# A change to a kernel

A Trainium2 kernel in Tile for eight cores. Each change is traced through the code before it is run; then its result is given, and at the end why.

## The inputs

From the reference program:

~~~python
kernel_name = 'mk_macaron_d2_jaxref_r8_d865b0'
~~~

The reference program's inputs, by name, type and shape, before any split over the cores:

~~~text
L0_attn_x: bfloat16 [8, 256, 128]
L0_attn_Wq: bfloat16 [128, 128]
L0_attn_Wk: bfloat16 [128, 128]
L0_attn_Wv: bfloat16 [128, 128]
L0_attn_Wo: bfloat16 [128, 128]
L0_attn_Wbeta: bfloat16 [16, 128]
L0_attn_rms_weight: bfloat16 [128]
L0_ffn_gate_w: bfloat16 [8, 128]
L0_ffn_gate_b: bfloat16 [8]
L0_ffn_w1: bfloat16 [8, 128, 512]
L0_ffn_b1: bfloat16 [8, 512]
L0_ffn_w2: bfloat16 [8, 512, 128]
L0_ffn_b2: bfloat16 [8, 128]
L1_attn_w_qkv: bfloat16 [128, 384]
L1_attn_w_out: bfloat16 [128, 128]
L1_attn_b_out: bfloat16 [128]
L1_attn_gamma: bfloat16 [128]
L1_attn_beta: bfloat16 [128]
L1_ffn_Wg: bfloat16 [128, 8]
L1_ffn_W1: bfloat16 [8, 128, 256]
L1_ffn_W2: bfloat16 [8, 256, 128]
~~~

## The kernel

This version passes the check below. Parts that the changes do not touch are left out, as marked.

~~~python
import ml_dtypes
import numpy as np
from concourse import bass, mybir
F32 = mybir.dt.float32
BF = mybir.dt.bfloat16
A = mybir.AluOpType
AF = mybir.ActivationFunctionType
AX = mybir.AxisListType
NC8 = [list(range(8))]
def input_shard_spec():
    return {"L0_attn_x": (("core_a", "core_b", "hbm"), None, None)}
def kernel(tc, ins, outs):
    nc = tc.nc
    V, S, G, PE = nc.vector, nc.scalar, nc.gpsimd, nc.tensor
    cand = np.array([-1, -2, -3, -4, -6, -8, -11, -14, -18, -22, -27, -32, -38, -44, -50, -58], dtype=np.float64)
    t0 = np.tile((2.0 ** cand[::-1]), 8).astype(np.float32)
    tab = np.zeros((128, 20), np.float64)
    tab[:, 0] = t0
    edges = np.concatenate([[0.0], 2.0 ** cand[::-1], [1.0]])
    c1 = np.tile(np.arange(1, 17), 8)
    for r in range(1, 6):
        tab[:, 3 + r] = c1 * 16.0 ** -r
# ... lines 23 to 31 left out
    maskd_c = np.tile(np.kron(-np.eye(8), np.ones((8, 1))), (2, 1))
# ... lines 33 to 42 left out
    with ExitStack() as st:
# ... lines 44 to 47 left out
        py = st.enter_context(tc.psum_pool(name="py", bufs=1))
        pm = st.enter_context(tc.psum_pool(name="pm", bufs=1))
        dp = st.enter_context(tc.tile_pool(name="dram", bufs=1, space=bass.MemoryType.DRAM))
        def ct(shape, dt, name):
            return cp.tile(shape, dt, name=name)
# ... lines 53 to 70 left out
        for q in range(4):
# ... lines 72 to 74 left out
            if q == 0:
                nc.sync.dma_start(out=b2[:], in_=ins["L0_ffn_b2"][:, :])
        wraw = ct([128, 4, 128], BF, "wraw")
        for i, n in enumerate(["Wq", "Wk", "Wv", "Wo"]):
            nc.sync.dma_start(out=wraw[:, i, :], in_=ins["L0_attn_" + n][:, :])
        wbr = ct([16, 128], BF, "wbr")
        nc.sync.dma_start(out=wbr[:], in_=ins["L0_attn_Wbeta"][:, :])
        rmsw = ct([32, 4], BF, "rmsw")
        nc.gpsimd.dma_start(out=rmsw[:], in_=ins["L0_attn_rms_weight"][:].rearrange("(g p) -> p g", p=32))
# ... lines 84 to 86 left out
        Wg = ct([128, 8], BF, "Wg")
        nc.sync.dma_start(out=Wg[:], in_=ins["L1_ffn_Wg"][:, :])
        wqkv = ct([128, 16, 24], BF, "wqkv")
        nc.sync.dma_start(out=wqkv[:], in_=ins["L1_attn_w_qkv"][:, :].rearrange("d (n c) -> d n c", n=16))
        wout = ct([128, 128], BF, "wout")
        nc.sync.dma_start(out=wout[:], in_=ins["L1_attn_w_out"][:, :])
        def bc(name, key):
            r = ct([128, 128], BF, name)
            nc.gpsimd.dma_start(out=r[:], in_=ins[key][:].partition_broadcast(128))
            return r
        bout = bc("bout", "L1_attn_b_out")
        gam = bc("gam", "L1_attn_gamma")
        bet = bc("bet", "L1_attn_beta")
        ident = ct([128, 128], BF, "ident")
        V.tensor_copy(ident[:], identf)
        blkb = ct([128, 128], BF, "blkb")
        trib = ct([128, 128], BF, "trib")
        ones = ct([128, 128], F32, "ones")
        V.memset(ones[:], 1.0)
        cnt = [0]
        def mt(shape, dt=F32, tag="m"):
            cnt[0] += 1
            return pm.tile(shape, dt, name=f"pm{cnt[0]}", tag=tag)
        def at(shape, dt, tag):
            cnt[0] += 1
            return cur[0].tile(shape, dt, name=f"a_{tag}_{cnt[0]}", tag="a_" + tag)
        def hps(shape, dt):
            cnt[0] += 1
            return ph.tile(shape, dt, name=f"hx{cnt[0]}", tag="h")
        def pyt(i, shape, dt):
            cnt[0] += 1
            return py.tile(shape, dt, name=f"pyx{cnt[0]}", offset=2048 * i)
        def py2(shape, dt, tag):
            cnt[0] += 1
            k_ = py2i[0] % 2
            py2i[0] += 1
            return py.tile(shape, dt, name=f"pz{cnt[0]}", offset=4096 * k_)
        py2i = [0]
        cur = [None]
        def wt(shape, dt, tag):
            cnt[0] += 1
            return wp.tile(shape, dt, name=f"{tag}_{cnt[0]}", tag=tag)
        gwT = ct([128, 8], F32, "gwT")
        p = mt([128, 8], BF)
        PE.transpose(p[:], gwr[:], ident[:8, :8])
        V.tensor_copy(gwT[:], p[:])
        b1T = ct([128, 32], F32, "b1T")
        p = mt([128, 32], BF)
        PE.transpose(p[:], b1r[:], ident[:32, :32])
        V.tensor_copy(b1T[:], p[:])
        x = ct([128, 2, 128], F32, "x")
        V.tensor_copy(x[:], xin[:])
        eps5 = ct([128, 1], F32, "eps5")
        V.memset(eps5[:], 1e-5)
        eps6 = ct([128, 1], F32, "eps6")
        V.memset(eps6[:], 1e-6 * 2.0 ** -40)
        def rsqrt(dst, src, eps):
            if eps is None:
                S.activation(out=dst, in_=src, func=AF.Ln)
            else:
                S.activation(out=dst, in_=src, func=AF.Ln, bias=eps5[:, 0:1])
            S.activation(out=dst, in_=dst, func=AF.Exp, scale=-0.5)
        def stats(src):
            mv, rs = [], []
            for T in range(2):
                stt = wt([128, 6], F32, f"bnst{T}")
                m_ = wt([128, 2], F32, f"bnmv{T}")
                V.bn_stats(out=stt[:], in_=src[:, T, :])
                V.bn_aggr(out=m_[:], in_=stt[:])
                mv.append(m_)
            for T in range(2):
                r_ = wt([128, 1], F32, f"bnrs{T}")
                S.activation(out=r_[:], in_=mv[T][:, 1:2], func=AF.Ln, bias=eps5[:, 0:1])
                rs.append(r_)
            for T in range(2):
                S.activation(out=rs[T][:], in_=rs[T][:], func=AF.Exp, scale=-0.5)
            return mv, rs
        wz = ct([128, 512], BF, "wz")
        V.memset(wz[:], 1.0)
        def warm_pe(n):
            if n:
                p = mt([128, 512], F32)
                for _ in range(n):
                    PE.matmul(p[:], lhsT=wz[:, 0:128], rhs=wz[:], start=True, stop=True)
        def ln_T(src, want_f32=True, warm=0):
            xn = wt([128, 2, 128], F32, "xn")
            mv, rs = stats(src)
            warm_pe(warm)
            ps = []
            for T in range(2):
                V.tensor_scalar(out=xn[:, T, :], in0=src[:, T, :], scalar1=mv[T][:, 0:1], scalar2=rs[T][:, 0:1],
                                op0=A.subtract, op1=A.mult)
                p = hps([128, 128], F32)
                PE.transpose(p[:], xn[:, T, :], identf)
                ps.append(p)
            xT = wt([128, 256], BF, "xT")
            if not want_f32:
                V.tensor_copy(xT[:, 0:128], ps[0][:])
                S.copy(xT[:, 128:256], ps[1][:])
                return xn, xT, None
            xTf = wt([128, 256], F32, "xTf")
            V.tensor_copy(xTf[:, 0:128], ps[0][:])
            S.copy(xTf[:, 128:256], ps[1][:])
            V.tensor_copy(xT[:, 128:256], ps[1][:])
            S.copy(xT[:, 0:128], ps[0][:])
            return xn, xT, xTf
        def logits(xTf, gT):
            lp = mt([128, 2, 8], F32)
            for T in range(2):
                PE.matmul(lp[:, T, :], lhsT=xTf[:, T * 128:(T + 1) * 128], rhs=gT[:], start=True, stop=True)
            return lp
        def softmax(lg, extra=None):
            s8 = wt([128, 2, 8], F32, "s8")
            ls = wt([128, 2, 8], F32, "ls")
            sm = wt([128, 2], F32, "sm")
            ex = wt([128, 2, 8], F32, "ex")
            rc = wt([128, 2], F32, "rc")
            for T in range(2):
                V.max(out=s8[:, T, :], in_=lg[:, T, :])
            V.tensor_tensor(out=ls[:], in0=lg[:], in1=s8[:, :, 0:1].broadcast_to([128, 2, 8]), op=A.subtract)
            S.activation(out=ex[:], in_=ls[:], func=AF.Exp)
            if extra:
                extra(s8)
            V.tensor_reduce(out=sm[:], in_=ex[:], axis=AX.X, op=A.add)
            V.reciprocal(rc[:], sm[:])
            return s8, ex, rc
        def hid_mm(xT, Wa, e, c2, bank=None):
            cnt[0] += 1
            hp = hps([128, 2, 256], F32) if bank is None else mt([128, 2, 256], F32) if bank < 0 else pyt(bank, [128, 2, 256], F32)
            for i in range(2):
                c = c2 * 2 + i
                PE.matmul(hp[:, i, :], lhsT=Wa[:, e, c * 128:(c + 1) * 128], rhs=xT[:], start=True, stop=True)
            return hp
        def hid_act(hp, e, c2, bias, k):
            cnt[0] += 1
            hs = w2p.tile([128, 2, 256], BF, name=f"hs{cnt[0]}", tag="hs")
# ... lines 223 to 232 left out
        def ffn0(warm, hook=None):
            xn, xT, xTf = ln_T(x, warm=warm)
            lp = logits(xTf, gwT)
            bk = lambda k: (None, None, None, 2, 3)[k % 5]
            hp = {k: hid_mm(xT, w1, k // 2, k % 2, bk(k)) for k in range(5)}
            hs = {0: hid_act(hp[0], 0, 0, b1T, 0)}
            lg = wt([128, 2, 8], F32, "lg")
            V.tensor_tensor(out=lg[:], in0=lp[:], in1=gb[:].unsqueeze(1).broadcast_to([128, 2, 8]), op=A.add)
            mk = wt([128, 2, 8], F32, "mk")
            g = wt([128, 2, 8], F32, "g")
            def extra(s8):
                V.tensor_tensor(out=mk[:], in0=lg[:], in1=s8[:, :, 1:2].broadcast_to([128, 2, 8]), op=A.is_ge)
                hs[1] = hid_act(hp[1], 0, 1, b1T, 1)
            s8, ex, rc = softmax(lg, extra)
            V.tensor_tensor(out=mk[:], in0=mk[:], in1=ex[:], op=A.mult)
            V.scalar_tensor_tensor(out=g[:], in0=mk[:], scalar=0.5, in1=rc[:].unsqueeze(2).broadcast_to([128, 2, 8]), op0=A.mult, op1=A.mult)
            for k in range(2, 5):
                hs[k] = hid_act(hp[k], k // 2, k % 2, b1T, k)
            for e in range(8):
                y = pyt(e % 2, [128, 2, 128], F32)
                for T in range(2):
                    for c in range(4):
                        PE.matmul(y[:, T, :], lhsT=hs[2 * e + c // 2][:, c % 2, T * 128:(T + 1) * 128], rhs=w2[:, e, c, :],
                                  start=(c == 0), stop=(c == 3))
                for T in range(2):
                    V.scalar_tensor_tensor(out=x[:, T, :], in0=y[:, T, :], scalar=g[:, T, e:e + 1],
                                           in1=x[:, T, :], op0=A.mult, op1=A.add)
                for k in (2 * e + 5, 2 * e + 6):
                    if k < 16:
                        hp[k] = hid_mm(xT, w1, k // 2, k % 2, bk(k))
                        hs[k] = hid_act(hp[k], k // 2, k % 2, b1T, k)
                if e == 2:
                    gT = wt([8, 256], BF, "gT")
                    p = mt([8, 256], F32)
                    for T in range(2):
                        PE.transpose(p[:, T * 128:(T + 1) * 128], g[:, T, :], identf)
                    V.tensor_copy(gT[:], p[:])
                if e == 5:
                    bp = mt([128, 2, 128], F32)
                    for T in range(2):
                        PE.matmul(bp[:, T, :], lhsT=gT[:, T * 128:(T + 1) * 128], rhs=b2[:], start=True, stop=True)
                    V.tensor_tensor(out=x[:], in0=x[:], in1=bp[:], op=A.add)
                if e == 5 and hook:
                    hook()
        def ffn1(dst):
            xn, xT, xTf = ln_T(x, warm=8)
            lp = logits(xTf, WgT)
            hp = {e: hid_mm(xT, W1, e, 0, 2 if e == 3 else None) for e in range(4)}
            s8, ex, rc = softmax(lp)
            wrm = pyt(1, [128, 512], F32)
            def dummies(n):
                for _ in range(n):
                    PE.matmul(wrm[:], lhsT=wz[:, 0:128], rhs=wz[:], start=True, stop=True)
            dummies(2)
            prep = wt([128, 2, 8, 16], F32, "prep")
            rcb = rc[:].unsqueeze(2).broadcast_to([128, 2, 8])
            for T in range(2):
                V.tensor_tensor(out=prep[:, T], in0=ex[:, T].unsqueeze(2).broadcast_to([128, 8, 16]),
                                in1=rc[:, T:T + 1].unsqueeze(2).broadcast_to([128, 8, 16]), op=A.mult)
            cnt[0] += 1
            mine = cur[0].tile([128, 256], F32, name=f"mine{cnt[0]}", tag=f"mine{cnt[0]}")
            every = cur[0].tile([128, 8, 256], F32, name=f"every{cnt[0]}", tag=f"every{cnt[0]}")
            for T in range(2):
                p = mt([128, 128], F32) if T else pyt(3, [128, 128], F32)
                PE.transpose(p[:], prep[:, T].rearrange("p a b -> p (a b)"), identf)
                V.tensor_copy(mine[:, T * 128:T * 128 + 128], p[:])
            dummies(2)
            with tc.collective(replica_groups=NC8, shared_outs=[every[:]], sems=1) as cc:
                (recv,) = cc.sems
                cc.remote_dma_broadcast_einops(every[:], mine[:], remote_sem=recv, repeat="R p f -> S p R f")
                cc.wait_inc(recv, 16, acquire=[every[:]])
            pr = wt([128, 2, 8], F32, "pr")
            V.tensor_tensor(out=pr[:], in0=ex[:], in1=rcb, op=A.mult)
            prs = wt([128, 2, 8], F32, "prs")
            V.tensor_scalar(out=prs[:], in0=pr[:], scalar1=float(2.0 ** 60), scalar2=None, op0=A.mult)
            prh = wt([128, 2, 8], F32, "prh")
            V.tensor_scalar(out=prh[:], in0=pr[:], scalar1=0.5, scalar2=None, op0=A.mult)
            ysb = at([128, 8, 2, 128], BF, "ysb")
            hs = {e: hid_act(hp[e], e, 0, None, 0) for e in range(4)}
            ys = []
            for e in range(8):
                if e % 2 == 0:
                    y = pyt(e // 2, [128, 2, 2, 128], F32)
                    ys.append(y)
                if e + 4 < 8:
                    hp[e + 4] = hid_mm(xT, W1, e + 4, 0, -1 if e == 0 else None)
                    hs[e + 4] = hid_act(hp[e + 4], e + 4, 0, None, 0)
                for T in range(2):
                    for c in range(2):
                        PE.matmul(y[:, e % 2, T, :], lhsT=hs[e][:, c, T * 128:(T + 1) * 128], rhs=W2[:, e, c, :],
                                  start=(c == 0), stop=(c == 1))
                if e in (1, 3):
                    V.tensor_copy(ysb[:, e - 1:e + 1], y[:])
            NV = 1072
            NA = 2048 - NV
            ev = every[:].rearrange("p a b -> p (a b)")
            ge = at([128, NV], BF, "ge")
            ga = at([128, NA], BF, "ga")
            tD = tA = tabs[:, 0:1]
            rrs = []
            for rnd in range(6):
                cn = wt([128, 1], F32, f"cn{rnd % 2}")
                ca = wt([128, 1], F32, f"ca{rnd % 2}")
                S.activation(out=ga[:], in_=ev[:, NV:], func=AF.Sign, scale=-1.0, bias=tA, accum_out=ca[:])
                if rnd in (1, 2):
                    S.copy(ysb[:, 2 * rnd + 2:2 * rnd + 4], ys[rnd + 1][:])
                warm_pe(4)
                V.tensor_scalar(out=ge[:], in0=ev[:, :NV], scalar1=tD, scalar2=NA / 2.0 - 255.5,
                                op0=A.is_ge, op1=A.add, accum_out=cn[:])
                rr = wt([128, 1], BF if 0 < rnd < 5 else F32, f"rr{rnd}")
                if 0 < rnd < 5:
                    pd, pa = pyt(rnd % 2, [128, 1], F32), hps([128, 1], F32)
                    for t_ in (pd, pa):
                        PE.matmul(t_[:], lhsT=identf, rhs=B_[:, rnd:rnd + 1], start=True, stop=False, skip_group_check=True)
                        for q in range(1, rnd):
                            PE.matmul(t_[:], lhsT=bls[q - 1][:], rhs=rrs[q][:], start=False, stop=False, skip_group_check=True)
                V.scalar_tensor_tensor(out=rr[:], in0=ca[:], scalar=0.5, in1=cn[:], op0=A.mult, op1=A.is_le)
                rrs.append(rr)
                if rnd == 0:
                    rf = wt([128, 2], F32, "rf")
                    V.tensor_scalar(out=rf[:], in0=tabs[:, 2:4], scalar1=rr[:, 0:1], scalar2=None, op0=A.mult)
                    cpn = pyt(0, [128, 2], F32)
                    PE.matmul(cpn[:], lhsT=blks, rhs=rf[:], start=True, stop=True)
                    w_ = wt([128, 1], BF, "w_")
                    V.tensor_scalar(out=w_[:], in0=cpn[:, 1:2], scalar1=float(2.0 ** -58), scalar2=None, op0=A.add)
                    lo0 = wt([128, 1], F32, "lo0")
                    V.tensor_copy(lo0[:], cpn[:, 0:1])
                    thr1 = wt([128, 1], F32, "thr1")
                    V.scalar_tensor_tensor(out=thr1[:], in0=tabs[:, 4:5], scalar=w_[:, 0:1], in1=lo0[:], op0=A.mult, op1=A.add)
                    tD = tA = thr1[:, 0:1]
                    w32 = wt([128, 1], F32, "w32")
                    G.tensor_copy(w32[:], w_[:])
                    bls = [wt([128, 128], BF, f"bls{q}") for q in range(4)]
                    B_ = wt([128, 5], F32, "B_")
                    ds = wt([128, 2], F32, "ds")
                    for q in range(4):
                        G.tensor_scalar(out=bls[q][:], in0=blkb[:], scalar1=w32[:, 0:1], scalar2=16.0 ** -(q + 1), op0=A.mult, op1=A.mult)
                        if q == 0:
                            G.tensor_scalar(out=B_[:], in0=tabs[:, 4:9], scalar1=w32[:, 0:1], scalar2=lo0[:, 0:1], op0=A.mult, op1=A.add)
                        if q == 1:
                            G.tensor_scalar(out=ds[:], in0=tabs[:, 9:11], scalar1=w32[:, 0:1], scalar2=None, op0=A.mult)
                elif rnd < 5:
                    for t_ in (pd, pa):
                        PE.matmul(t_[:], lhsT=bls[rnd - 1][:], rhs=rr[:], start=False, stop=True, skip_group_check=True)
                    tS = wt([128, 1], F32, f"tS{rnd % 2}")
                    S.copy(tS[:], pa[:])
                    tD, tA = pd[:, 0:1], tS[:, 0:1]
                else:
                    lo16 = wt([128, 1], F32, "lo16")
                    S.activation(out=lo16[:], in_=tA, func=AF.Identity, scale=1.0 / 16.0, bias=ds[:, 1:2])
                    S.preload_act_table_set("natural_log_exp_and_others")
            V.scalar_tensor_tensor(out=lo16[:], in0=rr[:], scalar=ds[:, 0:1], in1=lo16[:], op0=A.mult, op1=A.add)
            lob = wt([128, 8], F32, "lob")
            V.tensor_scalar(out=lob[:], in0=picks, scalar1=lo16[:, 0:1], scalar2=None, op0=A.mult)
            tp = mt([128, 8], F32)
            PE.matmul(tp[:], lhsT=ones[:], rhs=lob[:], start=True, stop=True)
            f = wt([128, 2, 8], F32, "f")
            V.tensor_tensor(out=f[:], in0=pr[:], in1=tp[:].unsqueeze(1).broadcast_to([128, 2, 8]), op=A.is_ge)
            V.scalar_tensor_tensor(out=f[:], in0=f[:], scalar=float(2.0 ** -100), in1=prs[:], op0=A.max, op1=A.mult)
            mx = wt([128, 2], F32, "mx")
            V.tensor_reduce(out=mx[:], in_=f[:], axis=AX.X, op=A.max)
            g = wt([128, 2, 8], F32, "g")
            for T in range(2):
                V.scalar_tensor_tensor(out=g[:, T, :], in0=f[:, T, :], scalar=mx[:, T:T + 1], in1=prh[:, T, :], op0=A.is_ge, op1=A.mult)
            dg = at([128, 2, 8, 128], BF, "dg")
            for T in range(2):
                yo = mt([128, 128], F32) if T else hps([128, 128], F32)
                for e in range(8):
                    if e == 6 or (e == 7 and T == 0):
                        G.tensor_tensor(out=dg[:, T, e], in0=ident[:], in1=g[:, T, e:e + 1].broadcast_to([128, 128]), op=A.mult)
                    elif e in (2, 5, 7):
                        S.activation(out=dg[:, T, e], in_=ident[:], func=AF.Copy, scale=g[:, T, e:e + 1])
                    else:
                        V.tensor_scalar(out=dg[:, T, e], in0=ident[:], scalar1=g[:, T, e:e + 1], scalar2=None, op0=A.mult)
                    PE.matmul(yo[:], lhsT=dg[:, T, e], rhs=ysb[:, e, T, :], start=(e == 0), stop=(e == 7))
                if T == 0:
                    yo0 = yo
            V.tensor_tensor(out=dst[:, 0], in0=x[:, 0], in1=yo0[:], op=A.add)
            V.tensor_tensor(out=dst[:, 1], in0=x[:, 1], in1=yo[:], op=A.add)
        def silu_from(ps, out):
            th = wt([128, 2, 128], F32, "th")
            S.activation(out=th[:], in_=ps, func=AF.Exp, scale=-1.0)
            V.tensor_scalar(out=th[:], in0=th[:], scalar1=1.0, scalar2=None, op0=A.add)
            V.reciprocal(th[:], th[:])
            V.tensor_tensor(out=out, in0=th[:], in1=ps, op=A.mult)
        def attn0():
            xn, xT, _ = ln_T(x, False)
            xTb = xT[:].rearrange("p (a j t) -> p t a j", a=2, t=4)
            zp = [pyt(hh, [128, 4, 128], F32) for hh in range(2)]
            for t in range(8):
                for g in range(4):
                    PE.matmul(zp[t // 4][32 * g:32 * g + 32, t % 4, 0:100], lhsT=xTb[:, t // 2, t % 2], rhs=Wcat[:, g, :],
                              start=True, stop=True, tile_position=(0, 32 * g))
            H = [slice(0, 4), slice(4, 8)]
            ek = at([128, 8, 36], F32, "ek")
            sgk = at([128, 8, 36], F32, "sgk")
            sgv = at([128, 8, 32], F32, "sgv")
            zq = at([128, 8, 32], F32, "zq")
            sbt = at([128, 8, 4], F32, "sbt")
# ... lines 432 to 467 left out
            for s_ in range(7):
                n_ = 7 - s_
                o_ = off[s_]
                V.tensor_copy(kgt[:, :, o_:o_ + n_], kb[:, :, s_ + 1:8])
                (S.copy if s_ < 5 else V.tensor_copy)(kgs[:, :, o_:o_ + n_], kb[:, :, s_:s_ + 1].broadcast_to([128, 32, n_]))
            K = at([128, 8, 4, 8], F32, "K")
            V.tensor_tensor(out=K[:], in0=kv4, in1=nr[:].unsqueeze(3).broadcast_to([128, 8, 4, 8]), op=A.mult)
            Vv = at([128, 8, 4, 8], F32, "Vv")
            for hh in range(2):
                V.tensor_tensor(out=Vv[:, H[hh]].rearrange("p t n h -> p t (n h)"), in0=sgv[:, H[hh]], in1=zp[hh][:, :, 68:100], op=A.mult)
                S.copy(zq[:, H[hh]], zp[hh][:, :, 36:68])
            BK = at([128, 8, 4, 8], F32, "BK")
            G.tensor_tensor(out=BK[:], in0=K[:], in1=sgk[:, :, 32:36].unsqueeze(3).broadcast_to([128, 8, 4, 8]), op=A.mult)
            R = at([128, 8, 4, 8], F32, "R")
            S.copy(R[:], Vv[:])
            z1 = at([128, 7, 4, 8], F32, "z1")
            z2 = at([128, 7, 4, 8], F32, "z2")
# ... lines 485 to 497 left out
            KT = [at([128, 8, 128], BF, f"KT{i}") for i in range(2)]
            for i, src in enumerate((kgt, kgs)):
                p = hps([128, 8, 128], BF)
                for h in range(8):
                    PE.transpose(p[:, h, :], src[:, 4 * h:4 * h + 4, :].rearrange("p n r -> p (n r)"), ident[:])
                S.copy(KT[i][:], p[:])
            Stf = at([128, 4, 32, 64], BF, "Csb")[:].rearrange("p g j c -> p (g j c)")[:, 0:24 * 128].rearrange("p (i x) -> p i x", x=128)
            def st_chunk(q):
                i0, i1 = 8 * q, min(8 * q + 8, 28)
                p = pyt(q, [128, 8, 128], BF)
                for i in range(i0, i1):
                    PE.transpose(p[:, i - i0, :], Sm[:, i].rearrange("p n c -> p (n c)"), ident[:])
                if q < 3:
                    S.copy(Stf[:, i0:i1], p[:])
                for nl in range(4):
                    o_ = 32 * nl
# ... lines 514 to 516 left out
                    else:
                        S.copy(dst, p[o_:o_ + 32, 0:i1 - i0])
            GtT = Gt[:].rearrange("p n r -> p r n")
            for s_ in range(1, 7):
# ... lines 521 to 537 left out
            def rep_bk(ts):
                for t in ts:
                    S.copy(BKr[:, t], BK[:, t].unsqueeze(3).broadcast_to([128, 4, 8, 8]))
            rep_bk(range(4))
            Qh = at([128, 8, 4, 8], BF, "Qh")
# ... lines 543 to 549 left out
            for h in range(1, 8):
                S.copy(Qh[:, h, :, 0:h], Qh[:, 0:h, :, h].rearrange("p h n -> p n h"))
            QT = at([32, 8, 128], BF, "QT")
            p = hps([32, 8, 128], BF)
            for h in range(8):
                PE.transpose(p[:, h, :], Qh[:, h].rearrange("p n d -> p (n d)"), ident[:])
            S.copy(QT[:], p[:])
            KK = at([128, 8, 8, 128], BF, "KK")
            for h in range(8):
# ... lines 559 to 562 left out
            def c_chunk(q):
                jc, gh = q // 2, q % 2
                cp = pyt(q % 4, [128, 2, 4, 64], F32)
                for gl in range(2):
                    for jl in range(4):
                        x_ = (2 * gh + gl) * 32 + jc * 4 + jl
                        PE.matmul(cp[:, gl, jl, :], lhsT=St[:, :, x_], rhs=KKv[:, :, x_], start=True, stop=True)
                (S.copy if q % 2 == 0 or q < 5 else V.tensor_copy)(Csb[:, 2 * gh:2 * gh + 2, jc * 4:jc * 4 + 4, :], cp[:])
            Qx = at([128, 4, 8, 32, 2], BF, "Qx")
            QTv = QT[:].rearrange("p h (a b j) -> p b h a j", a=2, b=2)
            for nl in range(4):
                p = hps([128, 16, 32], F32)
                for b_ in range(2):
                    PE.matmul(p[64 * b_:64 * b_ + 64], lhsT=rq_t[:, nl, :], rhs=QTv[:, b_], start=True, stop=True, tile_position=(0, 64 * b_))
                S.copy(Qx[:, nl].rearrange("p h j a -> p h a j"), p[:].rearrange("p (h a) j -> p h a j", a=2))
            rep_bk(range(4, 8))
            Rb = at([128, 8, 4, 8], BF, "Rb")
            S.copy(Rb[:], R[:])
            SQc = [at([128, 8, 4, 8, 8], BF, f"SQ{i}") for i in range(2)]
            def build_sq(jc, ds, eng=V):
                for d in ds:
                    o_ = SQc[jc % 2][:, d].rearrange("p n h j -> p (n h) j")
                    i_ = Qx[:].rearrange("p n h j a -> p (n h) (j a)")[:, :, jc * 8:jc * 8 + 8]
                    if eng is S:
                        S.activation(out=o_, in_=i_, func=AF.Copy, scale=maskd[:, d:d + 1])
                    else:
                        V.tensor_scalar(out=o_, in0=i_, scalar1=maskd[:, d:d + 1], scalar2=None, op0=A.mult)
# ... lines 590 to 608 left out
            SEQ = {2: (0,), 6: (1,), 8: (2,), 14: (4,), 15: (5,), 18: (6,), 19: (7,)}
            SEQ[22] = (8,)
            def q_act(j):
                for i in SEQ.get(j, ()):
                    q_op(i)
# ... lines 614 to 642 left out
            M = Ms[0]
            pT = at([128, 4, 2, 32], F32, "pT")
            sth = at([128, 4, 2, 2, 32], BF, "sth")
            G.memset(sth[:], 0.0)
            cc_ = hps([128, 4, 2, 2], F32)
            Psb = [at([128, 4, 8, 64], BF, f"Psb{i}") for i in range(2)]
            pps = {}
            def build_q(jc, nls):
                SQv = SQc[jc % 2][:].rearrange("p d n h j -> p n (h j) d")
                for nl in nls:
                    pps[jc, nl] = pyt(nl, [128, 8, 4, 2, 8], F32)
                    PE.matmul(pps[jc, nl][:].rearrange("p h j a d -> p (h j a) d"), lhsT=ident[:], rhs=SQv[:, nl],
                              start=True, stop=False, skip_group_check=True)
            def build_p(jc):
                for jl in range(4):
                    for g in range(4):
                        o_ = 64 * (g % 2)
                        x_ = g * 32 + jc * 4 + jl
                        for nl in range(4):
                            PE.matmul(pps[jc, nl][o_:o_ + 64, :, jl, g // 2, :], lhsT=Cx[32 * nl:32 * nl + 32, x_, :],
                                      rhs=KKv[32 * nl:32 * nl + 32, :, x_], start=False, stop=(jl == 3 and g >= 2),
                                      tile_position=(32 * nl, o_), skip_group_check=True)
            def evac(jc, nls, eng):
                for nl in nls:
                    dst = Psb[jc % 2][:, nl].rearrange("p a (h d) -> p a h d", d=8)
                    src = pps[jc, nl][:].rearrange("p h j a d -> p (j a) h d")
                    if eng is S:
                        S.copy(dst, src)
                    else:
                        V.tensor_copy(dst, src)
            def chain_mm(j):
                P_ = Psb[(j // 4) % 2]
                for nl in range(4):
                    PE.matmul(cc_[:, nl].rearrange("p a b -> p (a b)"), lhsT=P_[:, nl, 2 * (j % 4):2 * (j % 4) + 2, :].rearrange("p a c -> p (a c)"), rhs=sth[:, nl, :, :, j],
                              start=(j == 1 and nl == 0), stop=True, skip_group_check=True)
            def chain_add(j):
                for a_ in range(2):
                    for b_ in range(2):
                        i_, o_ = slice(64 * a_, 64 * a_ + 64), slice(64 * b_, 64 * b_ + 64)
                        V.tensor_tensor(out=sth[o_, :, a_, b_, j + 1], in0=cc_[i_, :, a_, b_], in1=pT[i_, :, b_, j], op=A.add)
# ... lines 683 to 686 left out
            evac(0, (2, 3), V)
            p = mt([128, 4, 2, 32], F32)
            for nl in range(4):
                for t in range(8):
                    for a_ in range(2):
                        PE.matmul(p[64 * a_:64 * a_ + 64, nl], lhsT=Pd[:, t, nl].rearrange("p h d -> p (h d)"), rhs=triv[:, a_],
                                  start=(t == 0), stop=(t == 7), tile_position=(0, 64 * a_), skip_group_check=True)
            V.tensor_copy(pT[:], p[:])
            for a_ in range(2):
                for b_ in range(2):
                    V.tensor_copy(sth[64 * b_:64 * b_ + 64, :, a_, b_, 1], pT[64 * a_:64 * a_ + 64, :, b_, 0])
            warm = mt([128, 512], F32)
            for jc in range(8):
                for jl in range(4):
# ... lines 701 to 703 left out
                    if jc < 7:
# ... lines 705 to 708 left out
                        elif jl == 2:
                            for _ in range(2):
                                PE.matmul(warm[:], lhsT=ident[:], rhs=KK[:, 0, 0:4, :], start=True, stop=True)
                        elif jc < 6:
                            build_q(jc + 2, (0, 1))
                    if 0 < j < 31:
                        chain_add(j)
                    q_act(j)
                    if jc < 7 and jl == 1:
                        evac(jc + 1, range(4), S)
                    if jc < 6 and jl < 3:
                        build_sq(jc + 2, range(0 if jc == 0 and jl == 0 else 2 * jl + 2, 2 * jl + 4))
                    if jc < 5 and jl == 3:
                        build_sq(jc + 3, (0, 1))
            mps = hps([128, 4, 64], F32)
            for nl in range(4):
                for g in range(4):
                    PE.matmul(mps[32 * g:32 * g + 32, nl, :], lhsT=sth[:, nl, g // 2, g % 2, :], rhs=ident2[:], start=True, stop=True, tile_position=(0, 32 * g))
            V.tensor_copy(M[:].rearrange("p h n d -> p n h d"), mps[:].rearrange("p n (h d) -> p n h d", d=8))
            prep_wo()
            op = [hps([32, 4, 128], F32), hps([32, 4, 128], F32)]
            r_ = at([128, 4, 8], BF, "r_")
            to = at([128, 8, 4, 8], BF, "to")
            OT = [at([32, 4, 32, 4], BF, f"OT{T}") for T in range(2)]
            OS = [at([32, 4, 32, 4], BF, f"OS{T}") for T in range(2)]
            rms = at([128, 2], F32, "rms")
            p2 = [pyt(T, [128, 128], F32) for T in range(2)]
            pss = [pyt(2 + T, [128, 1], F32) for T in range(2)]
            wrm = mt([128, 512], F32)
            def tail_pe(T):
                for g in range(4):
                    PE.matmul(pss[T][:], lhsT=OS[T][:, g].rearrange("p j t -> p (j t)"), rhs=wz[0:32, 0:1], start=(g == 0), stop=(g == 3))
                for g in range(4):
                    PE.matmul(p2[T][:], lhsT=OT[T][:, g].rearrange("p j t -> p (j t)"), rhs=woT[:, g, :], start=(g == 0), stop=(g == 3))
            def tail(T):
                S.activation(out=rms[:, T:T + 1], in_=pss[T][:], func=AF.Ln, scale=2.0 ** -47, bias=eps6[:, 0:1])
                S.activation(out=rms[:, T:T + 1], in_=rms[:, T:T + 1], func=AF.Exp, scale=-0.5)
                V.scalar_tensor_tensor(out=x[:, T], in0=p2[T][:], scalar=rms[:, T:T + 1], in1=x[:, T], op0=A.mult, op1=A.add)
            def out_t(t, tq):
                o_ = op[t % 2][:, t // 2]
                for a_ in range(8):
                    PE.matmul(o_, lhsT=tq[:, a_].rearrange("p n d -> p (n d)"), rhs=ident[:], start=(a_ == 0), stop=(a_ == 7))
                if t < 7:
                    PE.matmul(wrm[:], lhsT=ident[:], rhs=KK[:, 0, 0:4, :], start=True, stop=True)
                S.copy(OT[t % 2][:, :, :, t // 2].rearrange("p g j -> p (g j)"), o_)
                S.activation(out=OS[t % 2][:, :, :, t // 2].rearrange("p g j -> p (g j)"), in_=o_, func=AF.Square)
            with nc.allow_low_precision("the state at a block's start is bf16 already"):
# ... lines 756 to 775 left out
                for _ in range(2):
                    PE.matmul(wrm[:], lhsT=ident[:], rhs=KK[:, 0, 0:4, :], start=True, stop=True)
                tail(0)
                tail_pe(1)
            tail(1)
        def attn1():
# ... lines 782 to 787 left out
            for gr in range(4):
                p = hps([128, 2, 256], F32) if gr < 3 else pyt(2, [128, 2, 256], F32)
                for i, w in enumerate((wqp, wkp)):
                    PE.matmul(p[:, i], lhsT=w[:, gr].rearrange("p a b -> p (a b)"), rhs=xT[:], start=True, stop=True)
                (V.tensor_copy if gr % 2 else S.copy)(qk[:, gr], p[:])
            va = wt([128, 2, 16, 9], BF, "va")
            G.memset(va[:], 1.0)
            p = mt([128, 2, 16, 8], F32)
            for T in range(2):
                PE.matmul(p[:, T].rearrange("p a b -> p (a b)"), lhsT=xT[:, T * 128:(T + 1) * 128],
                          rhs=wv[:].rearrange("p a b -> p (a b)"), start=True, stop=True)
            V.tensor_copy(va[:, :, :, 0:8], p[:])
            oav = [pyt(T, [128, 16, 9], F32) for T in range(2)]
            wsb = {}
            def score(n):
                gr, sl = n // 4, n % 4
                sp = hps([128, 2, 256], F32) if n % 6 < 3 else mt([128, 2, 256], F32) if n % 6 == 3 else pyt(n % 6 - 2, [128, 2, 256], F32)
                for kt in range(2):
                    PE.matmul(sp[:, kt, :], lhsT=qk[32 * sl:32 * sl + 32, gr, 1, kt * 128:(kt + 1) * 128],
                              rhs=qk[32 * sl:32 * sl + 32, gr, 0, :], start=True, stop=True, tile_position=(32 * sl, 0))
                cnt[0] += 1
                w_ = wsb[n] = w2p.tile([128, 2, 256], BF, name=f"ws{cnt[0]}", tag="hs")
                if n % 2 == 0 or n == 7:
                    S.activation(out=w_[:], in_=sp[:], func=AF.Relu, scale=float(8 ** -0.5))
                else:
                    V.tensor_scalar(out=w_[:], in0=sp[:], scalar1=float(8 ** -0.5), scalar2=0.0, op0=A.mult, op1=A.max)
            def av(n):
                for T in range(2):
                    for kt in range(2):
                        PE.matmul(oav[T][:, n, :], lhsT=wsb[n][:, kt, T * 128:(T + 1) * 128], rhs=va[:, kt, n, :],
                                  start=(kt == 0), stop=(kt == 1))
            for n in range(6):
                score(n)
            for n in range(0, 16, 3):
                for m in range(n, min(n + 3, 16)):
                    av(m)
                for m in range(n + 6, min(n + 9, 16)):
                    score(m)
            ob = wt([128, 2, 16, 8], BF, "ob1")
            y = wt([128, 2, 128], F32, "yy")
            oT = wt([128, 256], BF, "oT")
            rds = [wt([128, 16], F32, f"rd{T}") for T in range(2)]
            for T in range(2):
                V.tensor_scalar(out=rds[T][:], in0=oav[T][:, :, 8], scalar1=1e-6, scalar2=None, op0=A.add)
            for T in range(2):
                V.reciprocal(rds[T][:], rds[T][:])
            for T in range(2):
                V.tensor_tensor(out=ob[:, T], in0=oav[T][:, :, 0:8], in1=rds[T][:].unsqueeze(2).broadcast_to([128, 16, 8]), op=A.mult)
                p = hps([128, 128], BF)
                PE.transpose(p[:], ob[:, T].rearrange("p a b -> p (a b)"), ident[:])
                (S.copy if T else V.tensor_copy)(oT[:, T * 128:T * 128 + 128], p[:])
            for T in range(2):
                p2 = mt([128, 128], F32) if T else hps([128, 128], F32)
                PE.matmul(p2[:], lhsT=oT[:, T * 128:(T + 1) * 128], rhs=wout[:], start=True, stop=True)
                V.tensor_tensor(out=y[:, T], in0=xnb[:, T], in1=p2[:], op=A.add)
            mv, rs = stats(y)
            for T in range(2):
                V.scalar_tensor_tensor(out=y[:, T], in0=y[:, T], scalar=mv[T][:, 0:1], in1=gam[:], op0=A.subtract, op1=A.mult)
                V.scalar_tensor_tensor(out=x[:, T], in0=y[:, T], scalar=rs[T][:, 0:1], in1=xb[:, T], op0=A.mult, op1=A.add)
        MS = mybir.EngineType
        Wcat = ct([128, 4, 100], BF, "Wcat")
        woT = ct([32, 4, 128], BF, "woT")
        def prep_w():
            for i, c0 in ((1, 0), (0, 36), (2, 68)):
                p = mt([128, 128], BF)
                PE.transpose(p[:], wraw[:, i, :], ident[:])
                S.copy(Wcat[:, :, c0:c0 + 32], p[:].rearrange("p (g c) -> p g c", g=4))
            p = mt([128, 16], BF)
            PE.transpose(p[:], wbr[:], ident[:16, :16])
            S.copy(Wcat[:, :, 32:36], p[:].rearrange("p (g c) -> p g c", g=4))
        with tc.manual_schedule(engines={MS.PE, MS.DVE, MS.Activation}):
            ffn0(0, prep_w)
        def prep_wo():
            p = mt([32, 4, 128], BF)
            for g in range(4):
                PE.transpose(p[:, g, :], wraw[:, 3, 32 * g:32 * g + 32], ident[:])
            for g in range(4):
                S.activation(out=woT[:, g], in_=p[:, g], func=AF.Copy, scale=rmsf[:, g:g + 1])
        rmsf = ct([32, 4], F32, "rmsf")
        G.tensor_scalar(out=rmsf[:], in0=rmsw[:], scalar1=2.0 ** -20, scalar2=None, op0=A.mult)
        ident2 = ct([128, 64], BF, "ident2")
        G.tensor_tensor(out=ident2[:], in0=ident[:, 0:64], in1=ident[:, 64:128], op=A.add)
        Sm = ct([128, 28, 4, 32], BF, "Sm")
        G.memset(Sm[:], 0.0)
        for nl in range(4):
            G.memset(Sm[:].rearrange("p a n b -> p (a n b)")[:, nl * 32:nl * 32 + 27 * 129 + 1:129], 1.0)
        St = ct([128, 128, 128], BF, "St")
        G.memset(St[:], 0.0)
        kgt, kgs = [ct([128, 32, 32], BF, n) for n in ("kgt", "kgs")]
        for t_ in (kgt, kgs):
            G.memset(t_[:, :, 28:32], 0.0)
        G.tensor_copy(blkb[:], blks)
        G.tensor_copy(trib[:], tri_t)
        WgT = ct([128, 8], F32, "WgT")
        G.tensor_copy(WgT[:], Wg[:])
        wqp = ct([128, 4, 4, 32], BF, "wqp")
        wkp = ct([128, 4, 4, 32], BF, "wkp")
        wv = ct([128, 16, 8], BF, "wv")
        G.memset(wqp[:], 0.0)
        G.memset(wkp[:], 0.0)
        wv4 = wqkv[:].rearrange("d (a b) c -> d a b c", a=4)
        G.tensor_copy(wqp[:, :, :, 0:8], wv4[:, :, :, 0:8])
        G.tensor_copy(wkp[:, :, :, 0:8], wv4[:, :, :, 8:16])
        G.tensor_copy(wv[:], wqkv[:, :, 16:24])
        with tc.sbuf_pool(name="a0", bufs=1) as cur[0]:
            with tc.manual_schedule(engines={MS.PE, MS.DVE, MS.Activation, MS.Pool}):
                attn0()
                ffn0(7)
        cur[0] = st.enter_context(tc.tile_pool(name="f1", bufs=1, reuse_waits="tile"))
        W1 = cur[0].tile([128, 8, 256], BF, name="W1")
        nc.sync.dma_start(out=W1[:], in_=ins["L1_ffn_W1"][:, :, :].rearrange("e d h -> d e h"))
        W2 = cur[0].tile([128, 8, 2, 128], BF, name="W2")
        nc.sync.dma_start(out=W2[:], in_=ins["L1_ffn_W2"][:, :, :].rearrange("e (c p) o -> p e c o", p=128))
        fin = ct([128, 2, 128], BF, "fin")
# ... lines 902 to 913 left out
~~~

## The check

Each version is built for the chip and then run in the instruction-level simulator with its race detector on. The run must end, and the outputs must be finite and agree with the reference within bounds. A version can fail by a data race, a semaphore race, a deadlock, NaN or inf, wrong values, a read of memory that it has not written, or a refusal by the build. The simulator fills memory that was never written with NaN and refuses most reads of bytes that still belong to an earlier tile. Tile gives a tile its slot at its first write; tiles of one tag take their slots in the order in which the code first writes them, while other ready work may be reordered; a deadlock over slots is found when the kernel is built. The race detector takes semaphore waits and drains, with what follows from them, as order. Queue order serves between TensorE's matmuls and transposes, except in the row-tile case below; on another engine it does not order a compute instruction's write after an earlier compute instruction's read, whatever the distance. It also counts as data races, when nothing orders them, two engines on one PSUM bank and 32-partition quadrant, reads included; two matmuls from different row tiles of one tiling mode into one bank and quadrant; and two Pool instructions in which different Q7 cores both read or both write the same 16 partitions, the cores being counted from each operand's start partition. A wait on an engine's compute instruction covers its earlier compute instructions. Most reads of SBUF or PSUM bytes last written under another tensor's name are refused, padding included.

## Change 1, to the kernel above

~~~diff
--- before.py
+++ after.py
@@ -126,6 +126,11 @@
         def wt(shape, dt, tag):
             cnt[0] += 1
             return wp.tile(shape, dt, name=f"{tag}_{cnt[0]}", tag=tag)
+        wz = ct([128, 512], BF, "wz")
+        V.memset(wz[:], 1.0)
+        p = mt([128, 512], F32)
+        for _ in range(5):
+            PE.matmul(p[:], lhsT=wz[:, 0:128], rhs=wz[:], start=True, stop=True)
         gwT = ct([128, 8], F32, "gwT")
         p = mt([128, 8], BF)
         PE.transpose(p[:], gwr[:], ident[:8, :8])
@@ -161,13 +166,13 @@
             for T in range(2):
                 S.activation(out=rs[T][:], in_=rs[T][:], func=AF.Exp, scale=-0.5)
             return mv, rs
-        wz = ct([128, 512], BF, "wz")
-        V.memset(wz[:], 1.0)
-        def warm_pe(n):
+        def warm_pe(n, half=0):
             if n:
                 p = mt([128, 512], F32)
                 for _ in range(n):
                     PE.matmul(p[:], lhsT=wz[:, 0:128], rhs=wz[:], start=True, stop=True)
+                if half:
+                    PE.matmul(p[:, 0:256], lhsT=wz[:, 0:128], rhs=wz[:, 0:256], start=True, stop=True)
         def ln_T(src, want_f32=True, warm=0):
             xn = wt([128, 2, 128], F32, "xn")
             mv, rs = stats(src)
@@ -272,7 +277,7 @@
                     for T in range(2):
                         PE.matmul(bp[:, T, :], lhsT=gT[:, T * 128:(T + 1) * 128], rhs=b2[:], start=True, stop=True)
                     V.tensor_tensor(out=x[:], in0=x[:], in1=bp[:], op=A.add)
-                if e == 5 and hook:
+                if e == 7 and hook:
                     hook()
         def ffn1(dst):
             xn, xT, xTf = ln_T(x, warm=8)
@@ -336,7 +341,7 @@
                 S.activation(out=ga[:], in_=ev[:, NV:], func=AF.Sign, scale=-1.0, bias=tA, accum_out=ca[:])
                 if rnd in (1, 2):
                     S.copy(ysb[:, 2 * rnd + 2:2 * rnd + 4], ys[rnd + 1][:])
-                warm_pe(4)
+                warm_pe(3, 1)
                 V.tensor_scalar(out=ge[:], in0=ev[:, :NV], scalar1=tD, scalar2=NA / 2.0 - 255.5,
                                 op0=A.is_ge, op1=A.add, accum_out=cn[:])
                 rr = wt([128, 1], BF if 0 < rnd < 5 else F32, f"rr{rnd}")
@@ -386,6 +391,7 @@
             V.tensor_scalar(out=lob[:], in0=picks, scalar1=lo16[:, 0:1], scalar2=None, op0=A.mult)
             tp = mt([128, 8], F32)
             PE.matmul(tp[:], lhsT=ones[:], rhs=lob[:], start=True, stop=True)
+            dummies(3)
             f = wt([128, 2, 8], F32, "f")
             V.tensor_tensor(out=f[:], in0=pr[:], in1=tp[:].unsqueeze(1).broadcast_to([128, 2, 8]), op=A.is_ge)
             V.scalar_tensor_tensor(out=f[:], in0=f[:], scalar=float(2.0 ** -100), in1=prs[:], op0=A.max, op1=A.mult)
@@ -848,15 +854,16 @@
         Wcat = ct([128, 4, 100], BF, "Wcat")
         woT = ct([32, 4, 128], BF, "woT")
         def prep_w():
+            p = hps([128, 3, 128], BF)
+            pb = hps([128, 16], BF)
+            for i in range(3):
+                PE.transpose(p[:, i], wraw[:, i, :], ident[:])
+            PE.transpose(pb[:], wbr[:], ident[:16, :16])
             for i, c0 in ((1, 0), (0, 36), (2, 68)):
-                p = mt([128, 128], BF)
-                PE.transpose(p[:], wraw[:, i, :], ident[:])
-                S.copy(Wcat[:, :, c0:c0 + 32], p[:].rearrange("p (g c) -> p g c", g=4))
-            p = mt([128, 16], BF)
-            PE.transpose(p[:], wbr[:], ident[:16, :16])
-            S.copy(Wcat[:, :, 32:36], p[:].rearrange("p (g c) -> p g c", g=4))
+                S.copy(Wcat[:, :, c0:c0 + 32], p[:, i].rearrange("p (g c) -> p g c", g=4))
+            S.copy(Wcat[:, :, 32:36], pb[:].rearrange("p (g c) -> p g c", g=4))
         with tc.manual_schedule(engines={MS.PE, MS.DVE, MS.Activation}):
-            ffn0(0, prep_w)
+            ffn0(3, prep_w)
         def prep_wo():
             p = mt([32, 4, 128], BF)
             for g in range(4):
~~~

### Trace

1. The hunks, in the order of the diff.
 - Hunk 1: `wz` and its memset move ahead of `gwT`. A new tile `p = mt([128, 512], F32)` (pool `pm`, tag "m") receives five 512-column matmuls.
 - Hunk 2: the old `wz` lines go. `warm_pe` gains `half`, one 256-column matmul into the same "m" tile.
 - Hunk 3: the ffn0 hook moves from `e == 5` to `e == 7`.
 - Hunk 4: `warm_pe(4)` becomes `warm_pe(3, 1)` in the six rounds of ffn1.
 - Hunk 5: `dummies(3)` is added after the `tp` matmul. It writes `wrm`, which is `pyt(1, [128, 512], F32)`, pool `py`, offset 2048.
 - Hunk 6: `prep_w` takes two `hps` tiles (tag "h"), [128,3,128] BF and [128,16] BF, in place of four "m" tiles. `ffn0(0, prep_w)` becomes `ffn0(3, prep_w)`.

2. Hunk 1. Is `wz` written before its first read? `V.memset(wz[:], 1.0)` covers all 128x512 elements under that name, and the matmuls follow it. The output is 512 fp32 = 2048 bytes, one bank. The stationary operand is `wz[:, 0:128]`, both operands are bf16 in SBUF, and every matmul has `start=True`. Nothing reads `p`, so its release depends on the five matmuls alone. The next "m" tile, the `gwr` transpose, then takes the slot. The chain memset, matmuls, transpose, `V.tensor_copy(gwT[:], p[:])` has no back edge. This part is runnable.

3. Hunks 2 and 4. `warm_pe(3, 1)` makes three matmuls over columns 0..511 and one over 0..255, all into one tile with one row tile (K=128). `wz[:, 0:256]` lies inside 512 columns. Later calls keep `half=0` by default. `warm_pe` still reads `wz`, which is defined earlier in the same function, so the closure finds it. In a round, the "m" tile opens and ends inside the call. The earlier "m" user, `hp[4]` (bank -1 at e=0), is consumed by its `hid_act` at e=0, before the rounds. This closes.

4. Hunk 6, `ffn0(3, ...)`. In `ln_T`, `warm_pe(3)` opens an "m" tile and ends it; `lp = mt([128, 2, 8], F32)` is the next. PE order is warm matmuls, transposes, logits, so `lp` finds the slot free. This closes.

5. Hunks 3 and 6, `prep_w`. Is there room in tag "h" at e=7? The lines that open `ph` are left out. Use in ffn0 suggests three without proving it: `bk` gives None for k = 0, 1, 2, and all three are written by PE before `hid_act(hp[2])`. The loop's last `hid_mm` is k=15, at e=5 (2*5+5), and its `hid_act` is emitted on the next line; k=16 is excluded. By e=7 every "h" tile of ffn0 has its reader emitted earlier, so two further slots come free with no wait on later code. The inside of `hid_act` is partly left out, but it takes `hp` and fills `hs`.

6. Contents of `prep_w`. `p` is 3*128*2 = 768 bytes and `pb` 32 bytes, each within one bank. Each transpose gives bf16 from bf16. By the Trainium skill's PSUM page, a transpose of 2-byte elements writes pairs and clears the bank's bits. The runs have 128 and 16 elements, both even, with starts at 0, 256 and 512 bytes, so each element lands at its own address, and nothing accumulates there. The copies use `p[:, i]` for (1,0), (0,36), (2,68), the same map as before, and 32:36 from `pb`. `Wcat` is complete over 0..99 and first read in attn0, after the hook. The two "h" tiles are different banks, and ScalarE's reads of `p` follow PE's writes through Tile's dependency. This closes.

7. Hunk 5. Who owns bank 1 of `py` when `dummies(3)` runs? The tile is made once: `wrm = pyt(1, [128, 512], F32)`, covering bytes 2048..4095. In the version before the change, its accesses are `dummies(2)` straight after it and `dummies(2)` after the `mine` transposes. After these, `wrm` is dead.

8. The later tiles on the same bytes, by hand: `y = pyt(e // 2, [128, 2, 2, 128], F32)` gives bank 0 at e=0, bank 1 at e=2, bank 2 at e=4, bank 3 at e=6. The tile at e=2 is 2*2*128*4 = 2048 bytes at offset 2048, exactly `wrm`'s bytes. `pd = pyt(rnd % 2, ...)` is in bank 1 again for rnd=1 and rnd=3. All three are first written between the second `dummies(2)` and the new `dummies(3)`.

9. Can `y` at e=2 get its bytes? A Tile release of a tile depends on all of its accessors. After the change, the accessors of `wrm` include the three matmuls behind `PE.matmul(tp[:], lhsT=ones[:], rhs=lob[:], ...)`. The first write of `y` at e=2 needs bytes 2048..4095, so it waits for the release of `wrm`.

10. Could the dummies run early and free the bank? They read only `wz`, so data would allow it. However, ffn1 runs inside `tc.manual_schedule(engines={MS.PE, MS.DVE, MS.Activation, MS.Pool})`, and PE is among the engines whose order is the code's. The `y` matmuls at e=2 stand ahead of the `tp` matmul and `dummies(3)` in PE's stream. Even apart from that order, the bank would be free early only if the scheduler moved them, which manual order excludes.

11. The cycle: matmul of `y` (e=2) waits for the release of `wrm`; the release waits for `dummies(3)`; `dummies(3)` stands behind that matmul in PE's queue. No other engine can break it.

12. Would explicit offsets merely alias instead? If they did, `wrm` is never read, and PE's late write follows DVE's last read of `pd` (rnd 3, read in rnd 4) through `lob` and `tp`, so no harm would show. The printed uses of `pyt` do not exercise such aliasing: `zp` is read out before `st_chunk`, each bank of `pps` is evacuated before the next `build_q` on that bank, `hp[3]` in bank 2 is consumed before `y` at e=4, and `ys[2]`, `ys[3]` are copied out in rounds 1 and 2 before any later tile on their banks. Each tile's lifetime ends before the next on its bytes begins. The new line is the only one that reaches back over another tile. The handling of overlapping offsets is not printed, which leaves some doubt.

13. Weighing: hunks 1 to 4 and 6 close. The one fault is hunk 5, a stale `wrm` whose life now spans `y` at e=2 and `pd` of rounds 1 and 3 on the same bank. The forecast is a deadlock over the slot, found when the kernel is built, with aliasing of offsets as the only way to a pass.

Verdict before the run: it deadlocks (chance of passing: 17 in 100).

### Result

The version deadlocked.

~~~text
concourse.bass_interp.DeadlockException: Deadlock detected!
Tile pyx387_2671 (needed by I-2677, InstMatmult from kernel.py::327) is waiting for a slot of tag 'offset=2048 bytes=2048 bufs=1 align_bytes=32' of pool 'py' (bufs=1); all of that tag's slots are held by pyx367_2615.
If the tiles on a line above must be live at the same time, raise bufs= for their tag or give some of them another tag.
If tiles on the same bytes must be live at the same time, give one of them other bytes, for example with offset= or a larger ring window.
Core 0, ins I-2678, InstMatmult from kernel.py::327 deadlocked waiting for instruction I-2677, InstMatmult from kernel.py::327 to start in instruction I-2678
Core 0, ins I-2679, InstMatmult from kernel.py::327 deadlocked waiting for instruction I-2678, InstMatmult from kernel.py::327 to start in instruction I-2679
Core 0, ins I-2682, InstMatmult from kernel.py::223 deadlocked waiting for instruction I-2680, InstMatmult from kernel.py::327 to start in instruction I-2682
Core 0, ins I-2683, InstMatmult from kernel.py::223 deadlocked waiting for instruction I-2682, InstMatmult from kernel.py::223 to start in instruction I-2683
Core 0, ins I-2685, InstActivation from kernel.py::229 deadlocked waiting for instruction I-2683, InstMatmult from kernel.py::223 to complete in instruction I-2685
Core 0, ins I-2685, InstActivation from kernel.py::229 deadlocked waiting for instruction I-2682, InstMatmult from kernel.py::223 to complete in instruction I-2685
Core 0, ins I-2686, InstMatmult from kernel.py::327 deadlocked waiting for instruction I-2683, InstMatmult from kernel.py::223 to start in instruction I-2686
Core 0, ins I-2686, InstMatmult from kernel.py::327 deadlocked waiting for instruction I-2678, InstMatmult from /opt
~~~

## Trying a fix

Steps 7 to 11 found it. Tile pyx387_2671, needed by I-2677 at line 327, is `y` at e=2; pyx367_2615, which holds offset=2048, is `wrm`, kept live by `dummies(3)`. The repair gives those matmuls a fresh tile on bank 1. The message is cut.

~~~diff
--- before.py
+++ after.py
@@ -392,4 +392,5 @@
             tp = mt([128, 8], F32)
             PE.matmul(tp[:], lhsT=ones[:], rhs=lob[:], start=True, stop=True)
+            wrm = pyt(1, [128, 512], F32)
             dummies(3)
             f = wt([128, 2, 8], F32, "f")
~~~

The old `wrm` ends with its second `dummies(2)`, so `y` at e=2 gets its bytes. The closure `dummies` picks up the rebound name. The fresh tile waits only for `pd` of round 3, whose last reader, the round 4 `tensor_scalar`, stands earlier; round 5 reads bank 0. Nothing reads the new tile, and attn1 uses the bank afterwards. The remaining risk is a second fault in `prep_w` at e=7 or in left-out lines; it looks small. Chance of passing: 90 in 100.

The patched version passed the check.

The run confirms that the patch cures the fault: the build completes and the check passes, though the patched version was not run on a chip. It gives up none of the change, and the three late matmuls stay where they were. It does not test the hunks one by one, so no single hunk is proven alone. The forecast's "attn1 uses the bank afterwards" rests on left-out lines, which hold that call.

## Why change 1 failed

The rule that decides the case is release after the last accessor: a captured tile stays live until its last access, read or write. Tiles placed by offset on overlapping bytes keep their first writes in program order, and each waits for the last use of those written earlier. Before the change, the last access to `wrm` was the second `dummies(2)`, ahead of `y` at e=2 in the code, and that protected these lines.

The call of ffn1 is left out, but the message shows PE held to the code's order: I-2682, a `hid_mm` matmul that reads nothing from `y`, waits for I-2680, a `y` matmul, to start.

On a chip. The build stops while the instructions are being ordered, so no program exists and nothing reaches a chip.

The trace in hindsight. The forecast was right, and steps 8, 9 and 11 decided it. Step 10 is unsupported where it puts ffn1 inside `tc.manual_schedule(engines={MS.PE, MS.DVE, MS.Activation, MS.Pool})`: the printed block with those engines holds `attn0()` and `ffn0(7)`. Its conclusion about PE's order is borne out by the message. In step 12, "`zp` is read out before `st_chunk`" and "The new line is the only one that reaches back over another tile" rest in part on left-out attn0 lines. Its open doubt, whether overlapping offsets merely alias, is settled: the message treats the offset as a slot with `bufs=1`. Step 5 inferred the depth of tag "h" from `bk`, since the line opening `ph` is left out; the patched version's pass is consistent with that.

To carry over. When a new access to a tile captured earlier is added, directly or through a helper, list every tile first written on overlapping bytes between that tile's first write and the new access. Any such tile waits for the captured one's last access, and the build deadlocks if that access is itself held behind the waiting write, as one engine's manual order holds it here.
